# A change to a kernel

A Trainium2 kernel in raw Bass. Each change is traced through the code before it is run; then its result is given, and at the end why.

## The inputs

From the reference program:

~~~python
kernel_name = 'mk_decoder_preln_d1_seqx_r8_6cd3f8'
~~~

The reference program's inputs, by name, type and shape:

~~~text
x: float32 [8, 128, 256]
ctx_2048: float32 [8, 128, 256]
L0_attn_Wq: float32 [256, 256]
L0_attn_bq: float32 [256]
L0_attn_Wk: float32 [256, 64]
L0_attn_bk: float32 [64]
L0_attn_Wv: float32 [256, 64]
L0_attn_bv: float32 [64]
L0_attn_Wo: float32 [256, 256]
L0_attn_bo: float32 [256]
L0_ffn_gate_w: float32 [16, 256]
L0_ffn_sgate_w: float32 [1, 256]
L0_ffn_w13: float32 [16, 352, 256]
L0_ffn_w2: float32 [16, 256, 176]
L0_ffn_shared_gate_up_w: float32 [1408, 256]
L0_ffn_shared_down_w: float32 [256, 704]
~~~

## The kernel

This version passes the check below. Parts that the changes do not touch are left out, as marked.

~~~python
from contextlib import ExitStack
import numpy as np
import concourse.bass as bass
from concourse import mybir
F32 = mybir.dt.float32
F32R = mybir.dt.float32r
BF16 = mybir.dt.bfloat16
U32 = mybir.dt.uint32
U16 = mybir.dt.uint16
ALU = mybir.AluOpType
ACT = mybir.ActivationFunctionType
AX = mybir.AxisListType
B, T, D = 8, 128, 256
NH, DH, NG = 16, 16, 4
PAD = 32
BLK = 4
ROWT = 4
KC = D // 128
QKV = NH * DH + 2 * NG * DH
ROT = NH * DH + NG * DH
TOPK = 4
NE, HE, HS = 16, 176, 704
HID = NE * HE + HS
NC = -(-HID // 128)
RING = 4
PARTS = 3
NCO = NE + 1
HALF = 512
NHALF = B * T // HALF
HB = B // NHALF
WROW = KC * 256 + D
SCALE = DH ** -0.5
EPS = 1e-5
MASKED = -1e30
def decoder_layer(nc, x_in, ctx_in, wqkv_in, bqkv_in, wo_in, bo_in, rope_in, masks_in, gate_in,
                  chunks_in, select_in, ident_in, iota_in, out):
    ctx = ExitStack()
    with ctx:
        def sb(name, shape, dt=F32):
            return ctx.enter_context(nc.sbuf_tensor(name, shape, dt))
        def bank(name, dt=F32):
            return ctx.enter_context(nc.psum_tensor(name, [128, 2048 // mybir.dt.size(dt)], dt))
        def sem(name):
            return ctx.enter_context(nc.semaphore(name))
        ident = sb("ident", [128, 128])
        ident_b = sb("ident_b", [128, 128], BF16)
        masks = sb("masks", [128, 2, BLK * 128], BF16)
# ... lines 48 to 85 left out
        values_t = sb("values_t", [128, BLK, 128])
        inv = sb("inv", [128, NH])
        attn = sb("attn", [128, D])
        attn_t = sb("attn_t", [128, KC, 128])
        values_tc = sb("values_tc", [128, BLK, 128])
        inv_c = sb("inv_c", [128, NH])
# ... lines 92 to 126 left out
        ps_s = [pb[g][:, :] for g in range(ROWT)]
        ps_x, ps_q, ps_o, ps_w = pb[4], pb[5], pb[6], pb[7]
        ps_g, ps_u, ps_c, ps_y, ps_t = [pb[0], pb[1]], [pb[2], pb[3]], pb[4], [pb[5], pb[6]], pb[7]
        x_first = sem("x_first")
# ... lines 131 to 155 left out
        qkt_psum = sem("qkt_psum")
        qt_ready = sem("qt_ready")
        kt_ready = sem("kt_ready")
# ... lines 159 to 161 left out
        probs_t_psum = [sem("probs_t_psum_s"), sem("probs_t_psum_c")]
        probs_t_ready = [[sem("probs_t_ready_s0"), sem("probs_t_ready_s1")],
                         [sem("probs_t_ready_c0"), sem("probs_t_ready_c1")]]
        values_psum = [sem("values_psum_s"), sem("values_psum_c")]
# ... lines 166 to 168 left out
        attn_ready = [sem("attn_ready_s"), sem("attn_ready_c")]
        attn_t_psum = sem("attn_t_psum")
        attn_t_ready = sem("attn_t_ready")
        wo_psum = sem("wo_psum")
        x2_ready = sem("x2_ready")
# ... lines 174 to 179 left out
        ct_psum = sem("ct_psum")
        ktc_ready = sem("ktc_ready")
        qc_psum = sem("qc_psum")
        qtc_ready = sem("qtc_ready")
        x3_ready = sem("x3_ready")
        xn3_ready = sem("xn3_ready")
        xt3_psum = sem("xt3_psum")
        xth_ready = sem("xth_ready")
        xtl_ready = sem("xtl_ready")
        lt_psum = sem("lt_psum")
        lt_ready = sem("lt_ready")
# ... lines 191 to 213 left out
        SELF, CROSS = 0, 1
        def store(sp, half, pair):
            m = 2 * half + pair
            sp.wait_ge(y_ready, m + 1)
            b = m * 2
            sp.dma_start(out[b:b + 2].rearrange("b p d -> p b d"), y[:, m, :, :]).then_inc(y_stored, 16)
        @block.sync
        def _(sp):
# ... lines 222 to 228 left out
            def load_chunk(n, c, r):
                if not isinstance(n, int) or n >= RING:
                    sp.wait_ge(wl_ready, n - RING + 1)
                    sp.wait_ge(co_psum, n - RING + 1)
                sp.dma_start(w_raw[:, r, :], chunks_in[bass.ds(c, 1)].rearrange("c p n -> p (c n)")).then_inc(w_loaded[r], 16)
                sp.dma_start(sel[:, r, :].bitcast(U16), select_in[bass.ds(c, 1)].rearrange("c p n -> p (c n)")).then_inc(w_loaded[r], 16)
# ... lines 235 to 245 left out
        def _(pool):
# ... lines 247 to 259 left out
            pool.wait_ge(ident_loaded, 16)
            pool.tensor_copy(ident_b[:, :], ident[:, :]).then_inc(ident_b_ready, 1)
            pool.wait_ge(var1_ready, 2)
            pool.tensor_tensor(rstd1[:, 2:B], ve1[:, 2:B], expo[:, 2:B], ALU.pow).then_inc(rstd1_ready, 1)
# ... lines 264 to 270 left out
            def inverse_deviation(kind, b):
                pool.wait_ge(ve_ready[kind], b + 1)
                pool.tensor_tensor(rstd2[:, kind:kind + 1], ve2[:, kind:kind + 1], expo[:, 0:1], ALU.pow
                                   ).then_inc(rstd_ready[kind], 1)
            def pad_context(c):
                if not isinstance(c, int) or c:
                    pool.wait_ge(values_psum[CROSS], 2 * c)
                pool.tensor_copy(c_pad[:, :, :, 0:DH],
                                 ctx_sb[:, bass.ds(c, 1), :].rearrange("p b (j g d) -> p (b j) g d", j=BLK, g=ROWT)
                                 ).then_inc(c_pad_ready, 1)
            def iteration(t, cross_on, tail_on):
                if cross_on:
                    pad_context(t - 1)
                if tail_on:
                    inverse_deviation(CROSS, t - 2)
                inverse_deviation(SELF, t)
# ... lines 287 to 292 left out
            def low_part(n, r):
                pool.wait_ge(wh_ready, n + 1)
                pool.tensor_tensor(w_l[:, r, :], w_raw[:, r, :], w_h[:, r, :].bitcast(F32), ALU.subtract
                                   ).then_inc(wl_ready, 1)
# ... lines 297 to 304 left out
        def _(act):
            act.dma_start(ident[:, :], ident_in).then_inc(ident_loaded, 16)
            act.dma_start(bqkv[:, :], bqkv_in.partition_broadcast(128)).then_inc(rope_loaded, 16)
            act.dma_start(masks[:, :, :].bitcast(U16), masks_in).then_inc(masks_loaded, 16)
            act.dma_start(bo[:, :], bo_in.partition_broadcast(128)).then_inc(wo_loaded, 16)
            act.dma_start(wo[:, :, :], wo_in.rearrange("(k p) n -> p k n", p=128)).then_inc(wo_loaded, 16)
            def front_a(f):
                act.wait_ge(xt1_psum, f + 1)
                act.activation(xt1[:, :, :], ps_w[:, 0:KC * 128].rearrange("p (k n) -> p k n", k=KC), ACT.Copy
                               ).then_inc(xt1_ready, 1)
            def front_c(f):
                act.wait_ge(qkt_psum, f + 1)
                act.activation(qt[:, :, :], ps_q[:, :].rearrange("p (j n) -> p j n", j=BLK), ACT.Copy, scale=SCALE
                               ).then_inc(qt_ready, 1)
            def cross_q(c):
                act.wait_ge(qc_psum, c + 1)
                act.activation(qtc[:, :, :], ps_q[:, :].rearrange("p (j n) -> p j n", j=BLK), ACT.Copy, scale=SCALE
                               ).then_inc(qtc_ready, 1)
            def exps(kind, b, u):
                for g in (2 * u, 2 * u + 1):
                    act.wait_ge(max_ready[kind], 4 * b + g + 1)
                    for j in range(BLK):
                        ins = act.activation(probs[:, g, j, :], ps_s[g][:, 128 * j:128 * j + 128], ACT.Exp,
                                             bias=neg_max[:, g, j:j + 1])
                    ins.then_inc(probs_ready[kind], 1)
            def take_probs_t(kind, b, g):
                act.wait_ge(probs_t_psum[kind], 4 * b + g + 1)
                act.activation(probs_t[:, g, :, :], ps_s[g].rearrange("p (j n) -> p j n", j=BLK), ACT.Copy
                               ).then_inc(probs_t_ready[kind][g // 2], 1)
            def take_values(b):
                act.wait_ge(values_psum[CROSS], 2 * b + 2)
                act.activation(values_tc[:, :, :], ps_o[:, :].rearrange("p (j n) -> p j n", j=BLK), ACT.Copy
                               ).then_inc(values_taken[CROSS], 1)
            def take_attn_t(b):
                act.wait_ge(attn_t_psum, b + 1)
                act.activation(attn_t[:, :, :], ps_x[:, 0:KC * 128].rearrange("p (k n) -> p k n", k=KC), ACT.Copy
                               ).then_inc(attn_t_ready, 1)
            def take_xth(b, source):
                act.wait_ge(xt3_psum, b + 1)
                act.activation(xth[:, :, bass.ds(b * T, T)],
                               source[:, 0:KC * 128].rearrange("p (k n) -> p k n", k=KC), ACT.Copy
                               ).then_inc(xth_ready, 1)
            def take_logits_t(half):
                act.wait_ge(lt_psum, half + 1)
                act.activation(logits_t[:, half * HALF:(half + 1) * HALF], ps_w[0:NCO + 1, :], ACT.Copy
                               ).then_inc(lt_ready, 1)
            def route_exps(half):
                bs = slice(half * HB, (half + 1) * HB)
                act.wait_ge(shifted_ready, half + 1)
                act.activation(ex[:, bs, :], ex[:, bs, :], ACT.Exp).then_inc(exps_ready, 1)
                act.activation(ex_g[:, bs], logits[:, bs, NE], ACT.Exp, scale=-1.0).then_inc(exps_ready, 1)
            def take_coefs(half):
                act.wait_ge(coef_psum, half + 1)
                act.activation(coef_t[:, half * HALF:(half + 1) * HALF], ps_w[0:PARTS * NCO, :].bitcast(BF16)[:, 0:HALF],
                               ACT.Copy).then_inc(coef_t_ready, 1)
            def iteration(t, cross_on, tail_on):
                if tail_on:
                    take_values(t - 2)
                exps(SELF, t, 0)
                front_a(t + 1)
                exps(SELF, t, 1)
                if cross_on:
                    cross_q(t - 1)
                take_probs_t(SELF, t, 2)
                if tail_on:
                    take_xth(t - 2, ps_x)
                if cross_on:
                    exps(CROSS, t - 1, 0)
                    exps(CROSS, t - 1, 1)
                front_c(t + 1)
                if cross_on:
                    take_probs_t(CROSS, t - 1, 2)
                take_attn_t(t)
            front_a(0)
            front_c(0)
            iteration(0, False, False)
            iteration(1, True, False)
            with act.Fori(2, B) as t:
                iteration(t, True, True)
            def high_part(n, r, m):
                act.wait_ge(w_loaded[r], 32 * (m + 1))
                if not isinstance(n, int) or n >= RING:
                    act.wait_ge(down_done, n - RING + 1)
                act.activation(w_h[:, r, :], w_raw[:, r, :], ACT.Copy).then_inc(wh_ready, 1)
            take_values(B - 2)
            high_part(0, 0, 0)
            take_logits_t(0)
            cross_q(B - 1)
            high_part(1, 1, 0)
            take_xth(B - 2, ps_x)
            exps(CROSS, B - 1, 0)
            exps(CROSS, B - 1, 1)
            take_probs_t(CROSS, B - 1, 1)
            take_probs_t(CROSS, B - 1, 2)
            route_exps(0)
            take_values(B - 1)
            take_coefs(0)
            def chunk(n, k, q, ahead=True):
                if ahead:
                    r = (k + 2) % RING
                    high_part(n + 2, r, q + (k + 2) // RING)
                act.wait_ge(up_psum, 2 * n + 1)
                if not isinstance(n, int) or n >= 2:
                    act.wait_ge(gu_ready, n - 1)
                act.activation(silu[:, k % 2, :], ps_g[k % 2][:, :], ACT.Silu).then_inc(silu_ready, 1)
                act.wait_ge(hid_ready, n + 1)
                if not isinstance(n, int) or n >= 2:
                    act.wait_ge(down_done, n - 1)
                act.activation(hid_h[:, k % 2, :], hid[:, k % 2, :], ACT.Copy).then_inc(hidh_ready, 1)
            turns = NC // RING
            for half in range(NHALF):
                if half == 0:
                    for k in range(RING):
                        chunk(k, k, 0)
                        if k == 0:
                            take_xth(B - 1, ps_w)
                        if k == 1:
                            take_logits_t(1)
                        if k == 2:
                            route_exps(1)
                    first = 1
                else:
                    first = 0
                with act.Fori(first, turns - 1) as i:
                    q = half * turns + i
                    for k in range(RING):
                        chunk(q * RING + k, k, q)
                q = half * turns + turns - 1
                for k in range(RING):
                    chunk(q * RING + k, k, q, ahead=half == 0 or k < RING - 2)
                    if half == 0 and k == 2:
                        take_coefs(1)
                act.wait_ge(down_done, (half + 1) * NC)
                act.activation(y_t[:, 0, :], ps_y[0][:, :], ACT.Copy).then_inc(yt_ready, 1)
        @block.vector
        def _(dve):
            def one(ap, i):
                return ap[:, bass.ds(i, 1), :].rearrange("p b d -> p (b d)")
            links = [0]
            def link(ins):
                links[0] += 1
                ins.then_inc(chain1, 1)
                dve.wait_ge(chain1, links[0])
            def first_norms(bs):
                done = bs.start
                for b in range(bs.start, bs.stop):
                    dve.bn_stats(stat1[:, b, :], x[:, b, :]).then_inc(stats1_ready, 1)
                for b in range(bs.start, bs.stop):
                    dve.wait_ge(stats1_ready, done + b + 1)
                    dve.bn_aggr(mv1[:, b, :], stat1[:, b, :]).then_inc(stats1_ready, 1)
                dve.wait_ge(stats1_ready, 2 * bs.stop)
                dve.tensor_scalar(ve1[:, bs], mv1[:, bs, 1], EPS, None, ALU.add).then_inc(var1_ready, 1)
            def front_n(f):
                dve.wait_ge(xt1_psum, f)
                dve.tensor_scalar(xn1[:, :], one(x, f), mv1[:, bass.ds(f, 1), 0], rstd1[:, bass.ds(f, 1)], ALU.subtract, ALU.mult).then_inc(xn1_ready, 1)
            def front_r(f):
                dve.wait_ge(qkv_psum, f + 1)
                dve.tensor_tensor(qkv[:, :], ps_w[:, 0:QKV], bqkv[:, :], ALU.add).then_inc(qkv_ready, 1)
                dve.wait_ge(qkv_ready, f + 1)
                halves = qkv[:, 0:ROT].rearrange("p (h s i) -> p h s i", s=2, i=DH // 2)
                sines = rope[:, 1, :].rearrange("p (h s i) -> p h s i", s=2, i=DH // 2)
                turn = swapped[:, :].rearrange("p (h s i) -> p h s i", s=2, i=DH // 2)
                dve.tensor_tensor(turned[:, :], qkv[:, 0:ROT], rope[:, 0, :], ALU.mult).then_inc(rope_step, 1)
                dve.tensor_tensor(turn[:, :, 0, :], halves[:, :, 1, :], sines[:, :, 0, :], ALU.mult).then_inc(rope_step, 1)
                dve.tensor_tensor(turn[:, :, 1, :], halves[:, :, 0, :], sines[:, :, 1, :], ALU.mult).then_inc(rope_step, 1)
            def front_p(f):
                dve.wait_ge(rope_step, 3 * (f + 1))
                nq = NH * DH
                dve.tensor_tensor(q_pad[:, :, :, 0:DH].rearrange("p j g d -> p g j d"),
                                  turned[:, 0:nq].rearrange("p (g j d) -> p g j d", g=NG, j=BLK),
                                  swapped[:, 0:nq].rearrange("p (g j d) -> p g j d", g=NG, j=BLK), ALU.add
                                  ).then_inc(qk_ready, 1)
                dve.tensor_tensor(k_pad[:, :, 0:DH],
                                  turned[:, nq:ROT].rearrange("p (g d) -> p g d", g=NG),
                                  swapped[:, nq:ROT].rearrange("p (g d) -> p g d", g=NG), ALU.add).then_inc(qk_ready, 1)
            def front_v(f):
                if not isinstance(f, int) or f:
                    dve.wait_ge(values_psum[SELF], 2 * f)
                dve.tensor_copy(v_pad[:, :, 0:DH], qkv[:, ROT:QKV].rearrange("p (g d) -> p g d", g=NG)
                                ).then_inc(v_ready, 1)
            def front_k(f):
                dve.wait_ge(qkt_psum, f + 1)
                dve.tensor_copy(kt[:, :], ps_w[:, 0:128]).then_inc(kt_ready, 1)
            def row_max(kind, b, u):
                for g in (2 * u, 2 * u + 1):
                    dve.wait_ge(scores_psum[kind], 4 * b + g + 1)
                    dve.tensor_reduce(neg_max[:, g, :], ps_s[g].rearrange("p (j n) -> p j n", j=BLK), AX.X, ALU.max,
                                      negate=True).then_inc(max_ready[kind], 1)
            def take_probs_t(kind, b, g):
                dve.wait_ge(probs_t_psum[kind], 4 * b + g + 1)
                dve.tensor_copy(probs_t[:, g, :, :], ps_s[g].rearrange("p (j n) -> p j n", j=BLK)
                                ).then_inc(probs_t_ready[kind][g // 2], 1)
            def take_values(b):
                dve.wait_ge(values_psum[SELF], 2 * b + 2)
                dve.tensor_copy(values_t[:, :, :], ps_o[:, :].rearrange("p (j n) -> p j n", j=BLK)
                                ).then_inc(values_taken[SELF], 1)
            def normalise(kind, b, inverse, result):
                dve.wait_ge(rows_psum[kind], b + 1)
                heads = ps_o[:, :].rearrange("p (h c) -> p h c", h=NH)
                dve.reciprocal(inverse[:, :], heads[:, :, DH]).then_inc(inv_ready[kind], 1)
                dve.wait_ge(inv_ready[kind], b + 1)
                if kind == SELF:
                    heads = heads.rearrange("p (j g) c -> p j g c", j=BLK)
                    dve.tensor_tensor(result[:, :].rearrange("p (g j d) -> p j g d", g=NG, j=BLK), heads[:, :, :, 0:DH],
                                      inverse[:, :].rearrange("p (j g) -> p j g", j=BLK).unsqueeze(3).broadcast_to([128, BLK, NG, DH]),
                                      ALU.mult).then_inc(attn_ready[kind], 1)
                else:
                    dve.tensor_tensor(result[:, :].rearrange("p (h d) -> p h d", h=NH), heads[:, :, 0:DH],
                                      inverse[:, :].unsqueeze(2).broadcast_to([128, NH, DH]), ALU.mult
                                      ).then_inc(attn_ready[kind], 1)
            def carry_wait(i):
                dve.memset(spare[:, i:i + 1], 0.0)
            def statistics(kind, b):
                rows, rows_ready = ((x2, x2_ready), (x3, x3_ready))[kind]
                dve.wait_ge(rows_ready, b + 1)
                carry_wait(2 * kind)
                dve.bn_stats(stat2[:, kind, :], one(rows, b)).then_inc(stat_ready[kind], 1)
                dve.wait_ge(stat_ready[kind], b + 1)
                carry_wait(2 * kind + 1)
                dve.bn_aggr(mv2[:, kind, :], stat2[:, kind, :]).then_inc(mv_ready[kind], 1)
                dve.wait_ge(mv_ready[kind], b + 1)
                dve.tensor_scalar(ve2[:, kind:kind + 1], mv2[:, kind, 1:2], EPS, None, ALU.add
                                  ).then_inc(ve_ready[kind], 1)
            def cross_rows(b):
                normalise(CROSS, b, inv_c, attn_c)
                dve.wait_ge(attn_ready[CROSS], b + 1)
                dve.tensor_tensor(one(x3, b), attn_c[:, :], one(x2, b), ALU.add).then_inc(x3_ready, 1)
            def third_norm(b):
                dve.wait_ge(rstd_ready[CROSS], b + 1)
                dve.tensor_scalar(xn3[:, :], one(x3, b), mv2[:, CROSS, 0:1], rstd2[:, CROSS:CROSS + 1],
                                  ALU.subtract, ALU.mult).then_inc(xn3_ready, 1)
            def take_xtl(b, source):
                dve.wait_ge(xth_ready, b + 1)
                cols = bass.ds(b * T, T)
                dve.tensor_tensor(xtl[:, :, cols], source[:, 0:KC * 128].rearrange("p (k n) -> p k n", k=KC),
                                  xth[:, :, cols].bitcast(F32), ALU.subtract).then_inc(xtl_ready, 1)
            def take_keys(c):
                dve.wait_ge(ct_psum, c + 1)
                dve.tensor_copy(ktc[:, :, :], ps_x[:, :].rearrange("p (j n) -> p j n", j=BLK)).then_inc(ktc_ready, 1)
            def iteration(t, cross_on, tail_on):
                front_n(t + 1)
                row_max(SELF, t, 0)
                if tail_on:
                    cross_rows(t - 2)
                row_max(SELF, t, 1)
                if not cross_on and not tail_on:
                    dve.wait_ge(x_rest, 16)
                    first_norms(slice(2, B))
                if cross_on:
                    take_keys(t - 1)
                if tail_on:
                    statistics(CROSS, t - 2)
                take_probs_t(SELF, t, 0)
                take_probs_t(SELF, t, 1)
                if tail_on:
                    third_norm(t - 2)
                take_probs_t(SELF, t, 3)
                front_r(t + 1)
                if cross_on:
                    row_max(CROSS, t - 1, 0)
                if tail_on:
                    take_xtl(t - 2, ps_x)
                front_p(t + 1)
                if cross_on:
                    row_max(CROSS, t - 1, 1)
                take_values(t)
                if cross_on:
                    take_probs_t(CROSS, t - 1, 0)
                    take_probs_t(CROSS, t - 1, 1)
                normalise(SELF, t, inv, attn)
                front_k(t + 1)
                front_v(t + 1)
                if cross_on:
                    take_probs_t(CROSS, t - 1, 3)
                dve.wait_ge(wo_psum, t + 1)
                if isinstance(t, int):
                    dve.wait_ge(xb_ready, 1)
                dve.tensor_tensor(one(x2, t), ps_w[:, 0:D], one(x2, t), ALU.add).then_inc(x2_ready, 1)
                statistics(SELF, t)
                dve.wait_ge(rstd_ready[SELF], t + 1)
                dve.tensor_scalar(qc_pad[:, :, :, 0:DH],
                                  one(x2, t).rearrange("p (j g d) -> p j g d", j=BLK, g=ROWT),
                                  mv2[:, SELF, 0:1], rstd2[:, SELF:SELF + 1], ALU.subtract, ALU.mult
                                  ).then_inc(xn2_ready, 1)
            dve.wait_ge(x_first, 16)
            dve.wait_ge(pads_ready, 10)
            first_norms(slice(0, 2))
            dve.wait_ge(rstd1_ready, 1)
            front_n(0)
            dve.wait_ge(rope_loaded, 32)
            front_r(0)
            front_p(0)
            front_v(0)
            front_k(0)
            iteration(0, False, False)
            dve.wait_ge(rstd1_ready, 2)
            iteration(1, True, False)
            with dve.Fori(2, B) as t:
                iteration(t, True, True)
            def over(ap, n):
                return ap.unsqueeze(2).broadcast_to([128, HB, n])
            def route_shift(half):
                bs = slice(half * HB, (half + 1) * HB)
                dve.wait_ge(logits_psum, half + 1)
                link(dve.tensor_copy(logits[:, bs, :],
                                     ps_w[:, 0:HB * (NCO + 1)].rearrange("p (b e) -> p b e", b=HB)[:, :, 0:NCO]))
                link(dve.tensor_reduce(top_l[:, bs], logits[:, bs, 0:NE], AX.X, ALU.max))
                dve.tensor_tensor(ex[:, bs, :], logits[:, bs, 0:NE], over(top_l[:, bs], NE), ALU.subtract
                                  ).then_inc(shifted_ready, 1)
            def route_top(half):
                bs = slice(half * HB, (half + 1) * HB)
                dve.wait_ge(exps_ready, 2 * half + 2)
                dve.tensor_scalar(ex_g1[:, bs], ex_g[:, bs], 1.0, None, ALU.add).then_inc(chain1, 1)
                dve.tensor_reduce(ex_sum[:, bs], ex[:, bs, :], AX.X, ALU.add).then_inc(chain1, 1)
                links[0] += 2
                for b in range(bs.start, bs.stop):
                    dve.max(top_v[:, b, :], ex[:, b, :]).then_inc(route, 1)
                for b in range(bs.start, bs.stop):
                    dve.wait_ge(route, 2 * bs.start + b - bs.start + 1)
                    dve.max_index(top_i[:, b, :], top_v[:, b, :], ex[:, b, :]).then_inc(route, 1)
                dve.wait_ge(chain1, links[0])
                dve.reciprocal(ex_inv[:, bs], ex_sum[:, bs]).then_inc(chain1, 1)
                dve.reciprocal(coef[:, bs, NE], ex_g1[:, bs]).then_inc(chain1, 1)
                links[0] += 2
                dve.wait_ge(route, 2 * bs.stop)
                link(dve.tensor_copy(top_f[:, bs, :], top_i[:, bs, :]))
            def route_pick(half):
                bs = slice(half * HB, (half + 1) * HB)
                for k in range(TOPK):
                    dve.tensor_tensor(picked[:, k, bs, :], iota[:, :].unsqueeze(1).broadcast_to([128, HB, NE]),
                                      over(top_f[:, bs, k], NE), ALU.is_equal).then_inc(chain1, 1)
                    links[0] += 1
                dve.wait_ge(chain1, links[0])
                for k in range(TOPK):
                    dve.tensor_tensor(picked[:, k, bs, :], picked[:, k, bs, :], over(top_v[:, bs, k], NE), ALU.mult
                                      ).then_inc(chain1, 1)
                    links[0] += 1
                dve.wait_ge(chain1, links[0])
                link(dve.tensor_tensor(picked[:, 0:2, bs, :], picked[:, 0:2, bs, :], picked[:, 2:4, bs, :], ALU.add))
                link(dve.tensor_tensor(picked[:, 0, bs, :], picked[:, 0, bs, :], picked[:, 1, bs, :], ALU.add))
                link(dve.tensor_tensor(coef[:, bs, 0:NE], picked[:, 0, bs, :], over(ex_inv[:, bs], NE), ALU.mult))
            def route_parts(half):
                bs = slice(half * HB, (half + 1) * HB)
                link(dve.tensor_copy(coef_b[:, bs, 0, :], coef[:, bs, :]))
                link(dve.tensor_tensor(coef_r[:, 0, bs, :], coef[:, bs, :], coef_b[:, bs, 0, :], ALU.subtract))
                link(dve.tensor_copy(coef_b[:, bs, 1, :], coef_r[:, 0, bs, :]))
                link(dve.tensor_tensor(coef_r[:, 1, bs, :], coef_r[:, 0, bs, :], coef_b[:, bs, 1, :], ALU.subtract))
                dve.tensor_copy(coef_b[:, bs, 2, :], coef_r[:, 1, bs, :]).then_inc(coef_ready, 1)
            dve.wait_ge(gate_loaded, 32)
            dve.tensor_copy(gate_h[:, :, :], gate[:, :, :]).then_inc(gate_h_ready, 1)
            dve.wait_ge(gate_h_ready, 1)
            dve.tensor_tensor(gate_l[:, :, :], gate[:, :, :], gate_h[:, :, :].bitcast(F32), ALU.subtract
                              ).then_inc(gate_l_ready, 1)
            cross_rows(B - 2)
            take_keys(B - 1)
            statistics(CROSS, B - 2)
            third_norm(B - 2)
            row_max(CROSS, B - 1, 0)
            take_xtl(B - 2, ps_x)
            route_shift(0)
            row_max(CROSS, B - 1, 1)
            take_probs_t(CROSS, B - 1, 0)
            take_probs_t(CROSS, B - 1, 3)
            route_top(0)
            route_pick(0)
            route_parts(0)
            cross_rows(B - 1)
            statistics(CROSS, B - 1)
            third_norm(B - 1)
            def chunk(n, k):
                dve.wait_ge(silu_ready, n + 1)
                dve.wait_ge(up_psum, 2 * n + 2)
                dve.tensor_tensor(gu[:, k % 2, :], silu[:, k % 2, :], ps_u[k % 2][:, :], ALU.mult).then_inc(gu_ready, 1)
                dve.wait_ge(gu_ready, n + 1)
                dve.wait_ge(co_psum, n + 1)
                if not isinstance(n, int) or n >= 2:
                    dve.wait_ge(hidl_ready, n - 1)
                dve.tensor_tensor(hid[:, k % 2, :], gu[:, k % 2, :], ps_c[:, :], ALU.mult).then_inc(hid_ready, 1)
                dve.wait_ge(hidh_ready, n + 1)
                dve.tensor_tensor(hid_l[:, k % 2, :], hid[:, k % 2, :], hid_h[:, k % 2, :].bitcast(F32), ALU.subtract
                                  ).then_inc(hidl_ready, 1)
            def finish(half):
                dve.wait_ge(down_done, (half + 1) * NC)
                dve.tensor_copy(y_t[:, 1, :], ps_y[1][:, :]).then_inc(yt_ready, 1)
            def sum_rows(half, pair):
                m = 2 * half + pair
                dve.wait_ge(y_psum, m + 1)
                dve.tensor_tensor(y[:, m, :, :], ps_t[:, :].rearrange("p (b d) -> p b d", b=2),
                                  x3[:, 2 * m:2 * m + 2, :], ALU.add).then_inc(y_ready, 1)
            for k in range(RING):
                chunk(k, k)
                if k == 0:
                    take_xtl(B - 1, ps_w)
                if k == 2:
                    route_shift(1)
            with dve.Fori(RING, NC - RING, RING) as n:
                for k in range(RING):
                    chunk(n + k, k)
            for k in range(RING):
                chunk(NC - RING + k, k)
                if k == 0:
                    route_top(1)
                if k == 1:
                    route_pick(1)
                    route_parts(1)
            finish(0)
            for k in range(RING):
                chunk(NC + k, k)
                if k < 2:
                    sum_rows(0, k)
            with dve.Fori(NC + RING, 2 * NC, RING) as n:
                for k in range(RING):
                    chunk(n + k, k)
            finish(1)
            for pair in range(2):
                sum_rows(1, pair)
        @block.tensor
        def _(pe):
            def front_a(f):
                pe.wait_ge(xn1_ready, f + 1)
                if not isinstance(f, int) or f >= 2:
                    pe.wait_ge(x2_ready, f - 1)
                for k in range(KC):
                    ins = pe.transpose(ps_w[:, 128 * k:128 * k + 128], xn1[:, 128 * k:128 * k + 128], ident[:, :])
                ins.then_inc(xt1_psum, 1)
            def front_b(f):
                pe.wait_ge(xt1_ready, f + 1)
                for k in range(KC):
                    ins = pe.matmul(ps_w[:, 0:QKV], xt1[:, k, :], wqkv[:, k, :], start=k == 0, stop=k == KC - 1)
                ins.then_inc(qkv_psum, 1)
            def front_c(f):
                pe.wait_ge(qk_ready, 2 * f + 2)
                if not isinstance(f, int) or f >= 2:
                    pe.wait_ge(qtc_ready, f - 1)
                for j in range(BLK):
                    pe.transpose(ps_q[:, 128 * j:128 * j + 128], q_pad[:, j, :, :].rearrange("p g d -> p (g d)"),
                                 ident[:, :])
                pe.transpose(ps_w[:, 0:128], k_pad[:, :, :].rearrange("p g d -> p (g d)"), ident[:, :]
                             ).then_inc(qkt_psum, 1)
            def scores(kind, b, u):
                queries = qt if kind == SELF else qtc
                for g in (2 * u, 2 * u + 1):
                    pe.matmul(ps_s[g], ident_b[:, :], masks[:, kind, :], start=True, stop=False)
                for j in range(BLK):
                    for g in (2 * u, 2 * u + 1):
                        rows = slice(PAD * g, PAD * g + DH)
                        keys = kt[rows, :] if kind == SELF else ktc[rows, j, :]
                        ins = pe.matmul(ps_s[g][:, 128 * j:128 * j + 128], queries[rows, j, :], keys,
                                        start=False, stop=j == BLK - 1)
                        if j == BLK - 1:
                            ins.then_inc(scores_psum[kind], 1)
            def transpose_probs(kind, b, u):
                for g in (2 * u, 2 * u + 1):
                    pe.wait_ge(probs_ready[kind], 4 * b + g + 1)
                    for j in range(BLK):
                        ins = pe.transpose(ps_s[g][:, 128 * j:128 * j + 128], probs[:, g, j, :], ident[:, :])
                    ins.then_inc(probs_t_psum[kind], 1)
            def values(kind, b, u):
                pe.wait_ge(probs_t_ready[kind][u], 2 * b + 2)
                if kind == SELF:
                    pe.wait_ge(v_ready, b + 1)
                for g in (2 * u, 2 * u + 1):
                    out_rows = slice(PAD * g, PAD * g + PAD)
                    if kind == SELF:
                        ins = pe.matmul(ps_o[out_rows, :], v_pad[:, g, :],
                                        probs_t[:, g, :, :].rearrange("p j n -> p (j n)"), start=True, stop=True)
                        continue
                    for j in range(BLK):
                        ins = pe.matmul(ps_o[out_rows, 128 * j:128 * j + 128], c_pad[:, j, g, :], probs_t[:, g, j, :],
                                        start=True, stop=True)
                ins.then_inc(values_psum[kind], 1)
            def turn_values(kind, b):
                pe.wait_ge(values_taken[kind], b + 1)
                for j in range(BLK):
                    ins = pe.transpose(ps_o[:, 128 * j:128 * j + 128], (values_t if kind == SELF else values_tc)[:, j, :],
                                       ident[:, :])
                ins.then_inc(rows_psum[kind], 1)
            def turn_attn(b):
                pe.wait_ge(attn_ready[SELF], b + 1)
                for k in range(KC):
                    ins = pe.transpose(ps_x[:, 128 * k:128 * k + 128], attn[:, 128 * k:128 * k + 128], ident[:, :])
                ins.then_inc(attn_t_psum, 1)
            def project(b):
                pe.wait_ge(attn_t_ready, b + 1)
                pe.wait_ge(kt_ready, b + 2)
                for k in range(KC):
                    ins = pe.matmul(ps_w[:, 0:D], attn_t[:, k, :], wo[:, k, :], start=k == 0, stop=k == KC - 1)
                ins.then_inc(wo_psum, 1)
            def cross_keys(c):
                pe.wait_ge(c_pad_ready, c + 1)
                pe.wait_ge(attn_t_ready, c + 1)
                for j in range(BLK):
                    ins = pe.transpose(ps_x[:, 128 * j:128 * j + 128],
                                       c_pad[:, j, :, :].rearrange("p g d -> p (g d)"), ident[:, :])
                ins.then_inc(ct_psum, 1)
            def cross_queries(c):
                pe.wait_ge(xn2_ready, c + 1)
                pe.wait_ge(qt_ready, c + 2)
                for j in range(BLK):
                    ins = pe.transpose(ps_q[:, 128 * j:128 * j + 128],
                                       qc_pad[:, j, :, :].rearrange("p g d -> p (g d)"), ident[:, :])
                ins.then_inc(qc_psum, 1)
            def third_norm(b, target):
                pe.wait_ge(xn3_ready, b + 1)
                for k in range(KC):
                    ins = pe.transpose(target[:, 128 * k:128 * k + 128], xn3[:, 128 * k:128 * k + 128], ident[:, :])
                ins.then_inc(xt3_psum, 1)
            def iteration(t, cross_on, tail_on):
                c = t - 1
                pe.wait_ge(qt_ready, t + 1)
                pe.wait_ge(kt_ready, t + 1)
                scores(SELF, t, 0)
                if tail_on:
                    turn_values(CROSS, t - 2)
                scores(SELF, t, 1)
                front_a(t + 1)
                if cross_on:
                    cross_keys(c)
                    cross_queries(c)
                transpose_probs(SELF, t, 0)
                front_b(t + 1)
                transpose_probs(SELF, t, 1)
                if cross_on:
                    pe.wait_ge(qtc_ready, t)
                    pe.wait_ge(ktc_ready, t)
                    pe.wait_ge(probs_t_ready[SELF][0], 2 * t + 2)
                    scores(CROSS, c, 0)
                if tail_on:
                    pe.wait_ge(attn_ready[CROSS], t - 1)
                values(SELF, t, 0)
                if tail_on:
                    third_norm(t - 2, ps_x)
                if cross_on:
                    pe.wait_ge(probs_t_ready[SELF][1], 2 * t + 2)
                    scores(CROSS, c, 1)
                values(SELF, t, 1)
                if cross_on:
                    transpose_probs(CROSS, c, 0)
                front_c(t + 1)
                turn_values(SELF, t)
                if cross_on:
                    transpose_probs(CROSS, c, 1)
                if tail_on:
                    pe.wait_ge(xtl_ready, t - 1)
                elif cross_on:
                    pe.wait_ge(ktc_ready, t)
                turn_attn(t)
                if cross_on:
                    values(CROSS, c, 0)
                project(t)
                if cross_on:
                    values(CROSS, c, 1)
            def three(outs, pairs_h, pairs_l, first, last):
                n = len(pairs_h)
                todo = [(pairs_h[k][0], pairs_h[k][1]) for k in range(n)]
                todo += [(pairs_h[k][0], pairs_l[k][1]) for k in range(n)]
                todo += [(pairs_l[k][0], pairs_h[k][1]) for k in range(n)]
                for i, (w, m) in enumerate(todo):
                    ins = pe.matmul(outs, w, m, start=first and i == 0, stop=last and i == len(todo) - 1,
                                    skip_group_check=not (first and last))
                return ins
            def route_logits(half):
                pe.wait_ge(gate_l_ready, 1)
                pe.wait_ge(xtl_ready, (half + 1) * HB)
                cols = slice(half * HALF, (half + 1) * HALF)
                three(ps_w[0:NCO + 1, :],
                      [(gate_h[:, k, :], xth[:, k, cols]) for k in range(KC)],
                      [(gate_l[:, k, :], xtl[:, k, cols]) for k in range(KC)], True, True).then_inc(lt_psum, 1)
            def turn_logits(half):
                pe.wait_ge(lt_ready, half + 1)
                for i in range(HB):
                    b = half * HB + i
                    ins = pe.transpose(ps_w[:, (NCO + 1) * i:(NCO + 1) * (i + 1)], logits_t[:, T * b:T * b + T],
                                       ident[0:NCO + 1, 0:NCO + 1])
                ins.then_inc(logits_psum, 1)
            def turn_coefs(half):
                pe.wait_ge(coef_ready, half + 1)
                for i in range(HB):
                    ins = pe.transpose(ps_w[0:PARTS * NCO, :].bitcast(BF16)[:, T * i:T * i + T],
                                       coef_b[:, half * HB + i, :, :].rearrange("p s e -> p (s e)"), ident_b[:, :])
                ins.then_inc(coef_psum, 1)
            pe.wait_ge(ident_loaded, 16)
            pe.wait_ge(pads_ready, 10)
            front_a(0)
            pe.wait_ge(wqkv_loaded, 16)
            front_b(0)
            front_c(0)
            pe.wait_ge(ident_b_ready, 1)
            pe.wait_ge(masks_loaded, 16)
            pe.wait_ge(wo_loaded, 32)
            iteration(0, False, False)
            iteration(1, True, False)
            with pe.Fori(2, B) as t:
                iteration(t, True, True)
            cross_keys(B - 1)
            turn_values(CROSS, B - 2)
            pe.wait_ge(x2_ready, B)
            route_logits(0)
            cross_queries(B - 1)
            turn_logits(0)
            pe.wait_ge(ktc_ready, B)
            third_norm(B - 2, ps_x)
            pe.wait_ge(qtc_ready, B)
            scores(CROSS, B - 1, 0)
            scores(CROSS, B - 1, 1)
            transpose_probs(CROSS, B - 1, 0)
            transpose_probs(CROSS, B - 1, 1)
            pe.wait_ge(attn_ready[CROSS], B - 1)
            values(CROSS, B - 1, 0)
            values(CROSS, B - 1, 1)
            def rows_of(n, k, half, early=False):
                cols = slice(half * HALF, (half + 1) * HALF)
                pe.wait_ge(wl_ready, n + 1)
                for part in range(2):
                    if not early:
                        pe.wait_ge([silu_ready, gu_ready][part], n - 1)
                    weights = [slice(256 * c + 128 * part, 256 * c + 128 * part + 128) for c in range(KC)]
                    three([ps_g, ps_u][part][k % 2][:, :],
                          [(w_h[:, k, weights[c]], xth[:, c, cols]) for c in range(KC)],
                          [(w_l[:, k, weights[c]], xtl[:, c, cols]) for c in range(KC)], True, True).then_inc(up_psum, 1)
            def coefs_of(n, k, half):
                if not isinstance(n, int) or n:
                    pe.wait_ge(hid_ready, n)
                pe.matmul(ps_c[:, :], sel[:, k, :], coef_t[:, half * HALF:(half + 1) * HALF], start=True, stop=True
                          ).then_inc(co_psum, 1)
            def up(n, k, half):
                rows_of(n, k, half)
                coefs_of(n, k, half)
            def down(n, k, last=False):
                pe.wait_ge(hidl_ready, n + 1)
                for m in range(KC):
                    rows = slice(KC * 256 + 128 * m, KC * 256 + 128 * m + 128)
                    ins = three(ps_y[m][:, :], [(w_h[:, k, rows], hid_h[:, k % 2, :])],
                                [(w_l[:, k, rows], hid_l[:, k % 2, :])], False, last)
                ins.then_inc(down_done, 1)
            def open_rows():
                for m in range(KC):
                    pe.matmul(ps_y[m][:, :], zero_b[0:1, 0:128], zero_b[0:1, :], start=True, stop=False,
                              skip_group_check=True)
            def turn_rows(half, pair):
                m = 2 * half + pair
                pe.wait_ge(yt_ready, 2 * half + 2)
                if m:
                    pe.wait_ge(y_ready, m)
                for i in range(2):
                    for k in range(KC):
                        at = T * (2 * pair + i)
                        ins = pe.transpose(ps_t[:, D * i + 128 * k:D * i + 128 * k + 128], y_t[:, k, at:at + T],
                                           ident[:, :])
                ins.then_inc(y_psum, 1)
            rows_of(0, 0, 0, early=True)
            turn_values(CROSS, B - 1)
            turn_coefs(0)
            rows_of(1, 1, 0, early=True)
            pe.wait_ge(coef_t_ready, 1)
            pe.wait_ge(xtl_ready, B - 1)
            coefs_of(0, 0, 0)
            third_norm(B - 1, ps_w)
            pe.wait_ge(attn_ready[CROSS], B)
            open_rows()
# ... lines 965 to 976 left out
            for half in range(NHALF):
# ... lines 978 to 990 left out
                for k in range(RING):
                    n = (half + 1) * NC - RING + k
                    if k < RING - 1:
                        up(n + 1, k + 1, half)
                    elif half + 1 < NHALF:
                        pe.wait_ge(coef_t_ready, 2)
                        up(n + 1, 0, half + 1)
# ... lines 998 to 1002 left out
def bf16_bits(table):
    return (table.astype(np.float32).view(np.uint32) >> 16).astype(np.uint16)
def lay_out(inputs):
# ... lines 1006 to 1017 left out
    got["rope_in"] = np.stack([np.tile(np.concatenate([cos, cos], 1), (1, heads)),
                               np.tile(np.concatenate([-sin, sin], 1), (1, heads))], axis=1).astype(f)
    i, j = np.arange(T)[:, None], np.arange(T)[None, :]
    seen = [(i >= j) & ((j >= i - 64) | (j < 4)), i >= j]
    got["masks_in"] = np.stack([np.tile(np.where(s, 0.0, MASKED), (1, BLK)) for s in seen], axis=1)
# ... lines 1023 to 1034 left out
    got["select_in"] = bf16_bits(np.tile(one, (1, PARTS, 1)))
# ... lines 1036 to 1038 left out
def kernel(**inputs):
    import concourse.bacc as bacc
    from concourse.bass_utils import run_bass_kernel_spmd
    arrays = lay_out(inputs)
    nc = bacc.Bacc("TRN2", target_bir_lowering=False, num_devices=1)
    args = {k: nc.dram_tensor(f"{k}_dram", v.shape, mybir.dt.from_np(v.dtype), kind="ExternalInput").ap()
            for k, v in arrays.items()}
    out = nc.dram_tensor("out_dram", (B, T, D), F32, kind="ExternalOutput").ap()
    decoder_layer(nc, out=out, **args)
    r = run_bass_kernel_spmd(nc, [{f"{k}_dram": v for k, v in arrays.items()}], core_ids=[0])
    return r.results[0]["out_dram"]
~~~

## The check

Each version is built for the chip and then run in the instruction-level simulator with its race detector on. The run must end, and the outputs must be finite and agree with the reference within bounds. A version can fail by a data race, a semaphore race, a deadlock, NaN or inf, wrong values, a read of memory that it has not written, or a refusal by the build. The simulator fills memory that was never written with NaN and refuses most reads of bytes that still belong to an earlier tile. The race detector takes semaphore waits and drains, with what follows from them, as order. Queue order serves between TensorE's matmuls and transposes, except in the row-tile case below; on another engine it does not order a compute instruction's write after an earlier compute instruction's read, whatever the distance. It also counts as data races, when nothing orders them, two engines on one PSUM bank and 32-partition quadrant, reads included; two matmuls from different row tiles of one tiling mode into one bank and quadrant; and two Pool instructions in which different Q7 cores both read or both write the same 16 partitions, the cores being counted from each operand's start partition. A wait on an engine's compute instruction covers its earlier compute instructions. Most reads of SBUF or PSUM bytes last written under another tensor's name are refused, padding included.

## Change 1, to the kernel above

~~~diff
--- before.py
+++ after.py
@@ -371,10 +371,10 @@
                 if cross_on:
                     exps(CROSS, t - 1, 0)
                     exps(CROSS, t - 1, 1)
+                take_attn_t(t)
+                if cross_on:
+                    take_probs_t(CROSS, t - 1, 2)
                 front_c(t + 1)
-                if cross_on:
-                    take_probs_t(CROSS, t - 1, 2)
-                take_attn_t(t)
             front_a(0)
             front_c(0)
             iteration(0, False, False)
@@ -393,10 +393,10 @@
             high_part(1, 1, 0)
             take_xth(B - 2, ps_x)
             exps(CROSS, B - 1, 0)
+            route_exps(0)
             exps(CROSS, B - 1, 1)
             take_probs_t(CROSS, B - 1, 1)
             take_probs_t(CROSS, B - 1, 2)
-            route_exps(0)
             take_values(B - 1)
             take_coefs(0)
             def chunk(n, k, q, ahead=True):
@@ -562,17 +562,18 @@
                 front_r(t + 1)
                 if cross_on:
                     row_max(CROSS, t - 1, 0)
+                take_values(t)
                 if tail_on:
                     take_xtl(t - 2, ps_x)
                 front_p(t + 1)
                 if cross_on:
                     row_max(CROSS, t - 1, 1)
-                take_values(t)
+                normalise(SELF, t, inv, attn)
                 if cross_on:
                     take_probs_t(CROSS, t - 1, 0)
+                front_k(t + 1)
+                if cross_on:
                     take_probs_t(CROSS, t - 1, 1)
-                normalise(SELF, t, inv, attn)
-                front_k(t + 1)
                 front_v(t + 1)
                 if cross_on:
                     take_probs_t(CROSS, t - 1, 3)
@@ -659,13 +660,13 @@
             take_keys(B - 1)
             statistics(CROSS, B - 2)
             third_norm(B - 2)
+            route_shift(0)
             row_max(CROSS, B - 1, 0)
             take_xtl(B - 2, ps_x)
-            route_shift(0)
             row_max(CROSS, B - 1, 1)
+            route_top(0)
             take_probs_t(CROSS, B - 1, 0)
             take_probs_t(CROSS, B - 1, 3)
-            route_top(0)
             route_pick(0)
             route_parts(0)
             cross_rows(B - 1)
@@ -710,8 +711,8 @@
             finish(0)
             for k in range(RING):
                 chunk(NC + k, k)
-                if k < 2:
-                    sum_rows(0, k)
+                if 1 <= k < 3:
+                    sum_rows(0, k - 1)
             with dve.Fori(NC + RING, 2 * NC, RING) as n:
                 for k in range(RING):
                     chunk(n + k, k)
@@ -832,27 +833,25 @@
                 if tail_on:
                     pe.wait_ge(attn_ready[CROSS], t - 1)
                 values(SELF, t, 0)
+                values(SELF, t, 1)
                 if tail_on:
                     third_norm(t - 2, ps_x)
                 if cross_on:
-                    pe.wait_ge(probs_t_ready[SELF][1], 2 * t + 2)
                     scores(CROSS, c, 1)
-                values(SELF, t, 1)
+                turn_values(SELF, t)
                 if cross_on:
                     transpose_probs(CROSS, c, 0)
                 front_c(t + 1)
-                turn_values(SELF, t)
-                if cross_on:
-                    transpose_probs(CROSS, c, 1)
                 if tail_on:
                     pe.wait_ge(xtl_ready, t - 1)
                 elif cross_on:
                     pe.wait_ge(ktc_ready, t)
                 turn_attn(t)
                 if cross_on:
+                    transpose_probs(CROSS, c, 1)
+                project(t)
+                if cross_on:
                     values(CROSS, c, 0)
-                project(t)
-                if cross_on:
                     values(CROSS, c, 1)
             def three(outs, pairs_h, pairs_l, first, last):
                 n = len(pairs_h)
@@ -896,16 +895,16 @@
             iteration(1, True, False)
             with pe.Fori(2, B) as t:
                 iteration(t, True, True)
-            cross_keys(B - 1)
-            turn_values(CROSS, B - 2)
             pe.wait_ge(x2_ready, B)
             route_logits(0)
+            turn_values(CROSS, B - 2)
+            cross_keys(B - 1)
             cross_queries(B - 1)
             turn_logits(0)
+            pe.wait_ge(qtc_ready, B)
             pe.wait_ge(ktc_ready, B)
+            scores(CROSS, B - 1, 0)
             third_norm(B - 2, ps_x)
-            pe.wait_ge(qtc_ready, B)
-            scores(CROSS, B - 1, 0)
             scores(CROSS, B - 1, 1)
             transpose_probs(CROSS, B - 1, 0)
             transpose_probs(CROSS, B - 1, 1)
~~~

### Trace

1. Hunks in order.
 - ACT `iteration`: `take_attn_t(t)`, `take_probs_t(CROSS, t - 1, 2)`, `front_c(t + 1)` are reversed (ps_x, ps_s[2], ps_q).
 - ACT tail: `route_exps(0)` goes between the two `exps(CROSS, B - 1, …)` (ex, exps_ready).
 - DVE `iteration`: `take_values(t)`, `normalise(SELF…)` and `front_k` move earlier (ps_o, values_t, attn, inv, kt).
 - DVE tail: `route_shift(0)` and `route_top(0)` move earlier (ps_w, ex, chain1).
 - DVE second half: `sum_rows(0, k - 1)` runs at k=1,2 (y_ready, y_psum).
 - PE `iteration`: `values(SELF, t, 1)`, `turn_values(SELF, t)` and `turn_attn` move earlier, `transpose_probs(CROSS, c, 1)` and `values(CROSS, c, 0)` later, and one wait is removed.
 - PE tail: `route_logits(0)` comes first; `scores(CROSS, B - 1, 0)` precedes `third_norm(B - 2, ps_x)`.

2. Removed wait. Can `scores(CROSS, c, 1)` overwrite ps_s[2..3] while ACT and DVE still copy SELF transposes? `values(SELF, t, 1)` now precedes it and contains `pe.wait_ge(probs_t_ready[kind][u], 2 * b + 2)`, the same semaphore and count. At t=2 that is 6, both takers' increments. The bank is free.

3. PE against DVE at t=2, c=1. `scores(CROSS,1,0)` has max inputs ready, so `row_max(CROSS,1,0)` runs. `take_values(2)` waits values_psum 6, reached by both SELF values, whose inputs come from ACT g2 and DVE g0, g1, g3, all earlier on their queues. PE then does `third_norm(0)` (xn3_ready 1, issued before DVE's g3 copy), `scores(CROSS,1,1)`, and `turn_values(SELF,2)` on values_taken 3. DVE's `take_xtl(0)` needs xth_ready 1, from ACT before its CROSS exps. `front_p(3)` releases `front_c(3)`. No cycle yet.

4. Rest of that trip. `normalise(SELF,2)` gets rows_psum 3 and releases `turn_attn(2)`, which also has xtl_ready 1. ACT passes `exps(CROSS,1,1)` because `row_max(CROSS,1,1)` precedes normalise. ACT takes attn_t, then g2, whose transpose PE issues after `turn_attn`. `project(2)` needs kt_ready 4: `front_k(3)` follows DVE's copy of CROSS g0, whose transpose is earlier on PE. The CROSS values then see g0..g3. ACT's late `front_c(3)` is needed only by the next trip's qt_ready 4.

5. PSUM reuse in the trip. ps_o: `values(CROSS)` comes after `turn_attn`'s wait on attn_ready[SELF], so normalise has finished reading. ps_x: `third_norm` follows ktc_ready t; `turn_attn` follows xtl_ready, itself after xth_ready. ps_w: `front_c` follows qk_ready, hence `front_r`; `project` waits kt_ready. ps_q: the next `cross_queries` waits qt_ready t+2.

6. SBUF reuse. Could `take_probs_t(CROSS…)` overwrite probs_t under SELF values? Its probs_t_psum increment comes after both SELF values on PE, and a wait covers earlier work. inv is rewritten after rows_psum t+1, behind PE's wait on attn_ready t. `front_v(t+1)` keeps values_psum 2(t+1). kt and qt writes follow qkt_psum, after `scores(SELF,t)`.

7. First trips. t=0: values, turn, `front_c(1)`, `turn_attn(0)`, `project(0)` with kt_ready 2 from `front_k(1)`. t=1 substitutes `pe.wait_ge(ktc_ready, t)` before `turn_attn`. t=7 works as t=2.

8. Tail. gate_l is DVE's first work, so `route_logits(0)` starts with xtl_ready 4 and x2_ready 8. ACT copies logits, then `cross_q(7)`. PE: turn_values, cross_keys, cross_queries, turn_logits. DVE: `cross_rows(6)`, `take_keys(7)`, `third_norm(6)`, then `route_shift(0)` on logits_psum 1, then `row_max`. PE reaches `scores(CROSS,7,0)` with ktc_ready 8, then `third_norm(6)` with xn3_ready 7. ACT's `take_xth(6)` and `exps(…,0)` follow; `route_exps(0)` has shifted_ready 1. `route_top(0)` waits exps_ready 2, issued before ACT's second exps, so no knot. ps_w is next written by `turn_coefs` after coef_ready. The chain1 users keep their order, so `links` agrees.

9. `sum_rows`. `turn_rows(0,1)` waits y_ready 1, now after DVE `chunk(NC+1)`, which needs PE's `up(NC+1)`. The placement of `turn_rows(0,1)` lies in omitted lines. If it stood before that `up`, PE and DVE would lock; after it, nothing locks. The printed lines show no such order.

10. Row tiles: the moved score matmuls still write separate banks per g, and their bank neighbours remain the same full-row mask matmul and transposes.

11. Forecast: a pass. The riskiest new access is `scores(CROSS, c, 1)` over ps_s[2..3], closed by the wait inside `values(SELF, t, 1)`; the remaining doubt is a hang around the unseen `turn_rows` calls.

Verdict before the run: it passes the check (chance of passing: 78 in 100).

### Result

The version passed the check.

## Why change 1 passed

A near version failed with a data race:

~~~text
PsumBankConflict: PSUM bank conflict (core 0): PE WRITE(bank7) and the earlier DVE READ(bank7) both use PSUM bank 7, partitions 0-31, and nothing orders them: the earlier instruction is DVE instruction #45 and engine PE is only synchronized with DVE instructions through #44.
Prior Instruction I-915 : DVE TensorCopy wait:S[qkt_psum]>=2 out=[dt.float32@kt_set:[[128, 128], [1, 128]]] in=[dt.float32@bank7_set:[[512, 128], [1, 128]]]  update:S[kt_ready]++1
[cut]
~~~

From that version to this one:

~~~diff
--- before.py
+++ after.py
@@ -338,5 +338,5 @@
             def take_attn_t(b):
                 act.wait_ge(attn_t_psum, b + 1)
-                act.activation(attn_t[:, :, :], ps_w[:, 256:256 + KC * 128].rearrange("p (k n) -> p k n", k=KC), ACT.Copy
+                act.activation(attn_t[:, :, :], ps_x[:, 0:KC * 128].rearrange("p (k n) -> p k n", k=KC), ACT.Copy
                                ).then_inc(attn_t_ready, 1)
             def take_xth(b, source):
@@ -784,5 +784,5 @@
                 pe.wait_ge(attn_ready[SELF], b + 1)
                 for k in range(KC):
-                    ins = pe.transpose(ps_w[:, 256 + 128 * k:384 + 128 * k], attn[:, 128 * k:128 * k + 128], ident[:, :])
+                    ins = pe.transpose(ps_x[:, 128 * k:128 * k + 128], attn[:, 128 * k:128 * k + 128], ident[:, :])
                 ins.then_inc(attn_t_psum, 1)
             def project(b):
@@ -794,6 +794,5 @@
             def cross_keys(c):
                 pe.wait_ge(c_pad_ready, c + 1)
-                if not isinstance(c, int) or c >= 2:
-                    pe.wait_ge(xtl_ready, c - 1)
+                pe.wait_ge(attn_t_ready, c + 1)
                 for j in range(BLK):
                     ins = pe.transpose(ps_x[:, 128 * j:128 * j + 128],
@@ -844,4 +843,8 @@
                     transpose_probs(CROSS, c, 0)
                 front_c(t + 1)
+                if tail_on:
+                    pe.wait_ge(xtl_ready, t - 1)
+                elif cross_on:
+                    pe.wait_ge(ktc_ready, t)
                 turn_attn(t)
                 if cross_on:
~~~

The near version's run points to the bank that `turn_attn(t)` writes. On the Vector queue, `normalise(SELF, t, inv, attn)` increments `attn_ready[SELF]`, and `front_k(t + 1)` reads `ps_w[:, 0:128]` after it. Of these two, PE has waited only for the first when `turn_attn` starts, through `attn_ready[SELF]`, so its transposes may run while that copy still reads.

In the near version they wrote `ps_w[:, 256 + 128 * k:384 + 128 * k]`: other columns, same bank 7. The message fits this. The earlier read is the kt copy with `S[qkt_psum]>=2`, that is `front_k(1)` in trip 0. PE is synchronised with DVE through #44; counted over the printed Vector instructions, #44 is normalise's multiply and #45 is the copy. The message does not print the PE write, but `turn_attn(0)` is the write to bank 7 that has waited for #44 and not for #45, since `project(0)` waits on `kt_ready`.

The passing version writes `ps_x[:, 128 * k:128 * k + 128]`, which is bank 4. The next write to bank 7 is `project`, held by `pe.wait_ge(kt_ready, b + 2)`, which covers `front_k(b + 1)`. The deciding rule is the check's bank and quadrant rule; the PSUM page of the Trainium skill likewise makes collisions go by bank and quadrant, not address.

The removed wait is replaced by the one inside `values(SELF, t, 1)`, `probs_t_ready[kind][u], 2 * b + 2`, now ahead of `scores(CROSS, c, 1)`.

The trace in hindsight. The forecast was right. Step 2 decided the removed wait: 2·2+2 = 6, same semaphore and count. Step 5 covered bank 7 with "`project` waits kt_ready" and bank 4 with its xtl_ready wait, though it did not spell out that `turn_attn` may overlap `front_k`; the near run shows why its bank matters. Recounted at t=2: values_psum 6, kt_ready 4, xtl_ready 1, rows_psum 3, all as the trace has them. Step 9 rested on left-out lines about the placement of `turn_rows`; the pass settles that they cause no hang in the simulator. It settles nothing about the chip.

To carry over. When PE and Vector calls are reordered around shared PSUM banks, check that each PE write waits for the last Vector read of that whole bank, not merely of its columns or of an earlier Vector result. For a removed wait, look for the same semaphore and count earlier on that queue.
